# A change to a kernel

A Trainium2 kernel in raw Bass. Each change is traced through the code before it is run; then its result is given, and at the end why.

## The inputs

From the reference program:

~~~python
kernel_name = 'mk_xattn_seq_d2_seqx_r4_954af4'
~~~

The reference program's inputs, by name, type and shape:

~~~text
x: float32 [16, 256, 512]
ctx_2048: float32 [16, 256, 512]
mask_1x1xSxS2_fc1: float32 [1, 1, 256, 256]
mask_Bx1xSxS2_ff1: float32 [16, 1, 256, 256]
L0_xattn_ln1_s: float32 [512]
L0_xattn_ln1_b: float32 [512]
L0_xattn_w_qkv: float32 [512, 1536]
L0_xattn_b_qkv: float32 [1536]
L0_xattn_w_ao: float32 [512, 512]
L0_xattn_b_ao: float32 [512]
L0_xattn_ln2_s: float32 [512]
L0_xattn_ln2_b: float32 [512]
L0_xattn_w_q: float32 [512, 512]
L0_xattn_b_q: float32 [512]
L0_xattn_w_kv: float32 [512, 1024]
L0_xattn_b_kv: float32 [1024]
L0_xattn_w_co: float32 [512, 512]
L0_xattn_b_co: float32 [512]
L0_xattn_ln3_s: float32 [512]
L0_xattn_ln3_b: float32 [512]
L0_xattn_w1: float32 [512, 2048]
L0_xattn_b1: float32 [2048]
L0_xattn_w2: float32 [2048, 512]
L0_xattn_b2: float32 [512]
L1_xattn_ln1_w: float32 [512]
L1_xattn_ln1_b: float32 [512]
L1_xattn_ln2_w: float32 [512]
L1_xattn_ln2_b: float32 [512]
L1_xattn_maa_x: float32 [512]
L1_xattn_maa_w: float32 [512]
L1_xattn_maa_k: float32 [512]
L1_xattn_maa_v: float32 [512]
L1_xattn_maa_r: float32 [512]
L1_xattn_maa_g: float32 [512]
L1_xattn_maa_w1: float32 [512, 160]
L1_xattn_maa_w2: float32 [5, 32, 512]
L1_xattn_time_decay: float32 [512]
L1_xattn_decay_w1: float32 [512, 64]
L1_xattn_decay_w2: float32 [64, 512]
L1_xattn_faaaa: float32 [32, 16, 1]
L1_xattn_Wr: float32 [512, 512]
L1_xattn_Wk: float32 [512, 512]
L1_xattn_Wv: float32 [512, 512]
L1_xattn_Wg: float32 [512, 512]
L1_xattn_Wo: float32 [512, 512]
L1_xattn_gn_w: float32 [512]
L1_xattn_gn_b: float32 [512]
L1_xattn_fmaa_k: float32 [512]
L1_xattn_fmaa_r: float32 [512]
L1_xattn_fWk: float32 [512, 512]
L1_xattn_fWr: float32 [512, 512]
L1_xattn_fWv: float32 [512, 512]
~~~

## The kernel

This version passes the check below. Parts that the changes do not touch are left out, as marked.

~~~python
from contextlib import ExitStack
import numpy as np
from concourse import mybir
F32 = mybir.dt.float32
F32R = mybir.dt.float32r
ALU = mybir.AluOpType
ACT = mybir.ActivationFunctionType
AX = mybir.AxisListType.X
P = 128
B, T, C = 16, 256, 512
KC = C // P
TC = T // P
# ... lines 13 to 16 left out
RH, RS = 32, 16
DM, NMIX = 32, 5
DD = 64
# ... lines 20 to 27 left out
COL_AT, NCOL = {}, 0
for _name, _n in COLUMNS:
    COL_AT[_name] = NCOL
# ... lines 31 to 35 left out
        self.at = {name: i for i, (name, _, _) in enumerate(uses)}
        self.per = {}
        self.order = {}
        for name, _, reader in uses:
# ... lines 40 to 43 left out
    def emptied(self, it, name):
        per = self.per[self.reader(name)]
        return it * per + (per + self.order[name])
# ... lines 47 to 52 left out
    def before(self, it, name):
        here = self.at[name]
        same = [u for u in self.uses if u[1] == self.unit(name)]
        k = same.index(self.uses[here])
        last = same[k - 1]
        per = self.per[last[2]]
        return last[2], it * per + (self.order[last[0]] + (per if k else 0))
def col(cols, name, c):
    return cols[:, COL_AT[name] + c:COL_AT[name] + c + 1]
# ... lines 62 to 71 left out
        last = nc.vector.tensor_scalar(xhat[:, tc, :], x[:, tc, :], mv[:, tc, 0:1], rstd[:, tc:tc + 1],
                                       ALU.subtract, ALU.mult)
    return last
def attentions(nc, d, w, dsem):
# ... lines 76 to 81 left out
    AT = {"xb": 1, "root": 4, "stats": 4, "apply": 6}
# ... lines 83 to 87 left out
    units = Units([(name, i % 4, "act" if name in ("lnT0", "lnT1", "v0", "v1") else "dve")
                   for i, name in enumerate(name for n in range(NH) for name in FILLS.get(n, []))])
    with ExitStack() as ctx:
        def sb(name, *shape, dtype=F32):
            return ctx.enter_context(nc.sbuf_tensor(tag + name, list(shape), dtype))
        def split(name, *shape):
            return sb(name + "_high", *shape, dtype=F32R), sb(name + "_low", *shape, dtype=F32R)
        def sem(name):
            return ctx.enter_context(nc.semaphore(tag + name))
# ... lines 97 to 120 left out
        HALVES = [(name, i) for name in "kqvo" for i in range(2)]
# ... lines 122 to 132 left out
        row_loaded, x_loaded, xb_loaded = sem("row_loaded"), sem("x_loaded"), sem("xb_loaded")
# ... lines 134 to 136 left out
        emptied = {"act": sem("emptied_act"), "dve": sem("emptied_dve")}
        stats_ready, rstd_ready, xhat_ready = sem("stats_ready"), sem("rstd_ready"), sem("xhat_ready")
# ... lines 139 to 155 left out
        def first(k):
            return isinstance(k, int) and k == 0
# ... lines 158 to 191 left out
                def load_weight(name):
                    sp.dma_start(stage[name], matrix(name, SELF)).then_inc(weight_loaded[name], 16)
# ... lines 194 to 196 left out
                sp.dma_start(w["ident"][:, :], d["ident"]).then_inc(dsem["ident"], 16)
                sp.dma_start(w["cols"][:, :], d["cols"]).then_inc(dsem["cols"], 16)
# ... lines 199 to 291 left out
                sp.dma_start(x_in[:, :, :], x3_d[0]).then_inc(dsem["x_next"], 16)
# ... lines 293 to 311 left out
                def body(k, parts):
                    for n in range(NH):
                        if n == AT["xb"] and "lag" in parts:
                            pool.wait_ge(xb_loaded, 16 * k)
                            nc.gpsimd.tensor_tensor(xb[:, :, :], xb[:, :, :],
                                                    row_out[:, parts["lag"], :].unsqueeze(1).to_broadcast([P, TC, C]),
                                                    ALU.add).then_inc(xb_ready, 1)
                        kk, h = behind(k, n, 1)
                        if ("lag" if n < 1 else "attn") in parts:
                            pool.wait_ge(rsum_ready, head(kk, h))
                            nc.gpsimd.tensor_tensor(prob[:, h % 4, :, :], prob[:, h % 4, :, :],
                                                    rsums[:, h, :].unsqueeze(2).to_broadcast([P, TC, T]),
                                                    ALU.mult).then_inc(prob_ready, 1)
                        if n == AT["root"] and "front" in parts:
                            pool.wait_ge(stats_ready, k + 2)
                            nc.gpsimd.tensor_tensor(rstd[:, :], ve[:, :], w["neghalf"][:, :],
                                                    ALU.pow).then_inc(rstd_ready, 1)
                        for name, c in quarters_at(k, n, ("q", "v", "o")):
                            split_quarter(name, c, CROSS)
                    if isinstance(k, int) and k == -1:
                        for name in ("k", "v", "o"):
                            for c in range(KC):
                                split_quarter(name, c, SELF)
                        pool.wait_ge(row_loaded, 32)
# ... lines 336 to 338 left out
                act.wait_ge(dsem["cols"], 16)
# ... lines 340 to 454 left out
                        nc.vector.scalar_tensor_tensor(low, u[:, 0:T], col(w["cols"], bias[phase], i), high, ALU.add,
                                                       ALU.subtract).then_inc(emptied["dve"], 1)
# ... lines 457 to 499 left out
                pe.wait_ge(dsem["ident"], 16)
# ... lines 501 to 585 left out
def phase_b(nc, d, w, dsem):
    with ExitStack() as ctx:
        def sb(name, *shape, dtype=F32):
            return ctx.enter_context(nc.sbuf_tensor("b_" + name, list(shape), dtype))
        def split(name, *shape):
            return sb(name + "_high", *shape, dtype=F32R), sb(name + "_low", *shape, dtype=F32R)
        def sem(name):
            return ctx.enter_context(nc.semaphore("b_" + name))
        NU = FC // 2
        units = Units([(f"up{i}", i % 6, "act") for i in range(NU)] +
                      [("down0", 6, "dve"), ("lnT0", 2, "act"), ("lnT1", 3, "act"), ("down1", 7, "dve")])
# ... lines 597 to 612 left out
        row_loaded, x_loaded, x4_stored = sem("row_loaded"), sem("x_loaded"), sem("x4_stored")
# ... lines 614 to 616 left out
        emptied = {"act": sem("emptied_act"), "dve": sem("emptied_dve")}
        stats_ready, rstd_ready, xhat_ready = sem("stats_ready"), sem("rstd_ready"), sem("xhat_ready")
# ... lines 619 to 633 left out
        with nc.Block() as block:
            @block.sync
            def _(sp):
# ... lines 637 to 654 left out
                sp.dma_start(x_in[:, :, :], x4_d[0]).then_inc(dsem["x_next"], 16)
# ... lines 656 to 659 left out
            def _(pool):
                def inverse_deviation(k):
                    pool.wait_ge(stats_ready, k)
                    nc.gpsimd.tensor_tensor(rstd[:, :], ve[:, :], w["neghalf"][:, :], ALU.pow).then_inc(rstd_ready, 1)
                inverse_deviation(1)
                pool.wait_ge(row_loaded, 16)
                with pool.Fori(0, B - 1) as it:
                    pool.wait_ge(x_loaded, 32 * it + 48)
                    nc.gpsimd.tensor_tensor(xb[:, :, :], xb[:, :, :],
                                            row_b2[:, :].unsqueeze(1).to_broadcast([P, TC, C]),
                                            ALU.add).then_inc(xb_ready, 1)
                    inverse_deviation(it + 2)
                pool.wait_ge(x_loaded, 32 * B)
# ... lines 673 to 678 stand in the diff
                    for i in which:
                        act.wait_ge(weights_loaded[i % 4], 16 * (i // 4 + 1))
# ... lines 681 to 726 left out
            def _(dve):
                dve.sem_inc(emptied["dve"], 2 * units.per["dve"])
                def low_parts(which):
                    for i in which:
                        high, low = pieces[i][1]
# ... lines 732 to 739 stand in the diff
                def split_lnT(it):
                    for a in range(2):
                        dve.wait_ge(emptied["act"], units.emptied(it + 1, f"lnT{a}"))
                        high, low = [x[:, 2 * a:2 * a + 2, :] for x in ln_parts]
                        nc.vector.tensor_tensor(low, lnT[:, 2 * a:2 * a + 2, :], high, ALU.subtract).then_inc(ln_split, 1)
                def gelu(it):
                    for i in range(NU + 2):
                        if i < NU:
# ... lines 748 to 751 left out
                            nc.vector.tensor_tensor(s, s, h[:, i % 4, :, :], ALU.mult).then_inc(inner_ready, 1)
                        if 1 <= i <= NU:
# ... lines 754 to 756 left out
                            nc.vector.scalar_tensor_tensor(act2[:, j % 2, :, :], hh[:, j % 4, :, :], 1.0,
                                                           h[:, j % 4, :, :], ALU.add, ALU.mult).then_inc(gelu_ready, 1)
                        if i >= 2:
                            j = i - 2
                            dve.wait_ge(gelu_high, it * NU + (j + 1))
                            high, low = [x[:, 2 * j:2 * j + 2, :] for x in act_parts]
# ... lines 763 to 770 stand in the diff
                            dve.wait_ge(xb_ready, it + 1)
                            dve.wait_ge(x4_stored, 16 * it + 16)
                        dve.wait_ge(filled, units.filled(it + 1, name))
                        nc.vector.scalar_tensor_tensor(x4[:, tc, :], ps[:, units.unit(name), :], 0.5, xb[:, tc, :],
                                                       ALU.mult, ALU.add).then_inc(emptied["dve"], 1)
# ... lines 776 to 787 left out
            def _(pe):
# ... lines 789 to 808 left out
                def item(it, last):
                    pe.wait_ge(ln_split, 2 * it + 2)
                    for i in range(NU):
                        u = unit(it, f"up{i}").rearrange("p (a n) -> p a n", a=2)
                        for a in range(2):
                            at = (2 * i + a) * P
# ... lines 815 to 838 left out
                with pe.Fori(0, B - 1) as it:
                    item(it, False)
# ... lines 841 to 846 stand in the diff
    ADD_XA = (0, 0, 4, 7, 9)
    TOGETHER = {"mk0": "mw0", "mk1": "mw1", "mv0": "mr0", "mv1": "mr1", "dec20": "mg0", "dec21": "mg1"}
    MIX_AT = {"w": (0, 0), "k": (2 * DM, 0), "v": (2 * DM, 1), "r": (0, 2), "g": (0, 1)}
    DVE_READS = ("g", "mw", "mk", "mr", "mv", "mg", "o", "v", "kv")
# ... lines 851 to 856 stand in the diff
        return "dve" if name[:-1] in DVE_READS else "act"
    def table(fills):
        order = [name for n in range(RS) for piece in fills.get(n, ((), ())) for name in piece]
        return Units([(name, i % 4, reader_of(name)) for i, name in enumerate(order)])
    units, units_0 = table(FILLS), table(FILLS_0)
# ... lines 862 to 872 left out
    with ExitStack() as ctx:
        def sb(name, *shape, dtype=F32):
            return ctx.enter_context(nc.sbuf_tensor("c_" + name, list(shape), dtype))
        def sem(name):
            return ctx.enter_context(nc.semaphore("c_" + name))
        state1 = sb("state1", P, KC)
        xaT = sb("xaT", P, KC, T + 1)
        sx = sb("sx", P, KC, T)
        xmix = sb("xmix", P, 2, KC, T)
# ... lines 882 to 885 left out
        kT, rT = sb("kT", P, 2, KC, T), sb("rT", P, 2, KC, T)
# ... lines 887 to 891 left out
        S = sb("S", P, 4, KC, T)
# ... lines 893 to 896 left out
        yT, rkT, sxc, kkT = b0, b0, b0, b0
# ... lines 898 to 902 left out
        norm = {n: (sb(n + "_stats", P, TC, 6), sb(n + "_mv", P, TC, 2), sb(n + "_ve", P, TC), sb(n + "_rstd", P, TC),
# ... lines 904 to 910 left out
        same_in = sb("same_in", P, P)
        centre = sb("centre", P, P)
# ... lines 913 to 919 stand in the diff
        ps = ctx.enter_context(nc.psum_tensor("c_ps", [P, 4, 2 * T], F32))
        weights_loaded = {n: sem(n + "_loaded") for n in WEIGHTS_C}
        consts_loaded, mix2_loaded = sem("consts_loaded"), sem("mix2_loaded")
# ... lines 923 to 925 left out
        bias_filled, bias_ready = sem("bias_filled"), sem("bias_ready")
        x_loaded, x5_loaded, s0_loaded, out_stored = sem("x_loaded"), sem("x5_loaded"), sem("s0_loaded"), sem("out_stored")
        filled = sem("filled")
        emptied = {"act": sem("emptied_act"), "dve": sem("emptied_dve")}
        stats_ready = {n: sem(n + "_stats_ready") for n in norm}
        rstd_ready = {n: sem(n + "_rstd_ready") for n in norm}
        xhat_ready = {n: sem(n + "_xhat_ready") for n in norm}
        sx_ready, xxx_scaled, xxx_ready = sem("sx_ready"), sem("xxx_scaled"), sem("xxx_ready")
        xj_ready, rk_ready, vh_ready, vl_ready = sem("xj_ready"), sem("rk_ready"), sem("vh_ready"), sem("vl_ready")
        upper_moved, v_stacked = sem("upper_moved"), sem("v_stacked")
        th_ready, g_used = sem("th_ready"), sem("g_used")
        w_ready, vb_filled, scanned = sem("w_ready"), sem("vb_filled"), sem("scanned")
# ... lines 938 to 948 left out
        def pair(x, i):
            return x[:, 2 * i:2 * i + 2, :]
        def flat(x):
            return x.rearrange("p c n -> p (c n)")
# ... lines 953 to 956 left out
        def first(k):
            return isinstance(k, int) and k == 0
        def step_of(k, name):
            return LN1_AT[name] if name in LN1_AT and isinstance(k, int) and k == -1 else AT[name]
        def after_front(k):
            return isinstance(k, int) and k >= B - 1
        def before(k, start):
            return isinstance(k, int) and k < start
# ... lines 965 to 971 stand in the diff
                body(k, ("wkv", "back", "front", "ln1", "norm", "t"), 1)
                body(k + 1, ("wkv", "back", "front", "ln1", "norm", "t"), 0)
            body(B - 3, ("wkv", "back", "front", "ln1", "norm", "t"), 1)
            body(B - 2, ("wkv", "back", "front"), 0)
            body(B - 1, ("wkv", "back"), 1)
            body(B, ("back",), 0)
        with nc.Block() as block:
            @block.sync
            def _(sp):
                sp.sem_inc(out_stored, 16)
                def load_front(s):
                    if isinstance(s, int) and s == 0:
                        sp.sem_inc(x_loaded, 16)
                    else:
                        sp.dma_start(x_in[:, :, :], x_d[s]).then_inc(x_loaded, 16)
                    sp.dma_start(state1[:, :], d["state_cols"][s][:, 1, :]).then_inc(x_loaded, 16)
                def load_s0(s, par):
                    sp.dma_start(s0[:, par, :, :], d["s0"][s]).then_inc(s0_loaded, 16)
                def load_weight(n):
                    dst = mix2[DD:2 * DD, 2, :] if n == "decay_w2" else w[n][0:P]
                    if n == "Wv":
                        dst = g2T[:, :, :, :].rearrange("p a (c b) n -> p (a c) (b n)", b=2)
                    sp.dma_start(dst, d[n]).then_inc(weights_loaded[n], 16)
                load_weight("maa_w1")
                load_front(0)
                for j in range(NMIX):
                    row, place = MIX_AT["wkvrg"[j]]
# ... lines 999 to 1012 stand in the diff
                load_s0(0, 0)
                for n in ("Wg", "Wo", "fWk", "fWr", "fWv"):
                    load_weight(n)
# ... lines 1016 to 1026 left out
                def body(k, parts, par):
                    if "back" in parts:
                        sp.wait_ge(out_stored, 16 * k)
                        sp.dma_start(x5[:, :, :], x_d[k - 1]).then_inc(x5_loaded, 16)
                        sp.dma_start(state0[:, :], d["state_cols"][k - 1][:, 0, :]).then_inc(x5_loaded, 16)
                    if "front" in parts and not before(k, 0):
                        if not first(k):
                            sp.wait_ge(z_ready, k * RS)
                        load_s0(k + 1, 1 - par)
                    if "ln1" in parts and not before(k, 0):
                        sp.wait_ge(emptied["act"], units.emptied(k + 1, "xaT1"))
                        load_front(k + 2)
                    if "front" in parts:
                        stack_v(k + 1, 1 - par)
                    if "back" in parts:
                        if last(k):
                            for i in range(TC):
                                sp.wait_ge(out_ready, k + i)
                                sp.dma_start(out_d[k - 1][:, i, :], x5[:, i, :]).then_inc(out_stored, 16)
                            return
                        sp.wait_ge(out_ready, k)
                        sp.dma_start(out_d[k - 1], x5[:, :, :]).then_inc(out_stored, 16)
# ... lines 1049 to 1051 left out
            def _(pool):
# ... lines 1053 to 1060 left out
                def inverse_deviation(name, count):
                    _, mv, ve, rstd, shift = norm[name]
                    pool.wait_ge(stats_ready[name], count)
                    nc.gpsimd.tensor_tensor(rstd[:, :], ve[:, :], neghalf[:, :], ALU.pow)
                    nc.gpsimd.drain()
                    nc.gpsimd.tensor_tensor(shift[:, :], shift[:, :], rstd[:, :], ALU.mult).then_inc(rstd_ready[name], 1)
                def add_xa(k, name):
                    pool.wait_ge(emptied["dve"], table_of(k).emptied(k + 2, "m" + name + "1"))
                    xj = xmix[:, (MIX.index(name) + 1) % 2, :, :]
# ... lines 1070 to 1083 left out
                def back(k, n, other):
# ... lines 1085 to 1101 left out
                    if n == AT["out"]:
                        pool.wait_ge(gated_ready, k)
                        nc.gpsimd.tensor_tensor(x5[:, :, :], x5[:, :, :], by_token(rrt), ALU.add).then_inc(out_ready, 1)
                def shifted(transposed):
                    pool.wait_ge(emptied["act"], transposed)
                    nc.gpsimd.tensor_tensor(sx[:, :, :], xaT[:, :, 0:T], xaT[:, :, 1:T + 1],
                                            ALU.subtract).then_inc(sx_ready, 1)
                def add_x(count):
                    pool.wait_ge(xxx_scaled, count)
                    nc.gpsimd.tensor_tensor(xmix[:, 0, :, :], xmix[:, 0, :, :], xaT[:, :, 1:T + 1],
                                            ALU.add).then_inc(xxx_ready, 1)
                def body(k, parts, par):
                    for n in range(RS):
                        if "wkv" in parts:
                            pool.wait_ge(scanned, half(k, n, 1))
                            nc.gpsimd.tensor_tensor(S[:, n % 4, :, :], S[:, n % 4, :, :], rT[:, par, :, :],
# ... lines 1118 to 1138 stand in the diff
                act.wait_ge(zeros_ready, 1)
                act.sem_inc(emptied["act"], units.per["act"])
                def constants():
                    act.wait_ge(consts_loaded, 16)
                    nc.scalar.copy(gather[:, 24:32], same_in[:, :].rearrange("p (h j) -> p h j", j=RS)[:, :, 0])
                    by_place = w["ident"][:, :].rearrange("p (h o i) -> p i o h", o=4, i=4)
                    for i in range(4):
                        nc.scalar.copy(perm[:, 0, 32 * i:32 * i + 32].rearrange("p (o h) -> p o h", o=4), by_place[:, i, :, :])
                    for i in range(4):
                        nc.scalar.copy(perm[:, 1, 32 * i:32 * i + 32].rearrange("p (o h) -> p o h", o=4),
                                       by_place[:, (i + 2) % 4, :, :])
                    for c in range(KC):
                        op = nc.scalar.activation(same_u[:, c, :].rearrange("p (j h) -> p j h", j=RS),
# ... lines 1152 to 1157 stand in the diff
                    act.wait_ge(weights_loaded["Wv"], 16)
                    staged = g2T[:, :, :, :].rearrange("p a (c b) n -> p (a c) (b n)", b=2)
                    for m in range(KC):
                        for i in range(4):
                            at = m * P + 32 * ((i + 2 * (m // 2)) % 4)
                            op = nc.scalar.copy(
                                w["Wv"][:, :, at:at + 32].rearrange("p c (o h) -> p c o h", o=4),
                                staged[:, :, m * P:(m + 1) * P].rearrange("p c (h o i) -> p c i o h", o=4, i=4)[:, :, i, :, :])
                    op.then_inc(wv_ready, 1)
                def halve_fwv():
                    act.wait_ge(weights_loaded["fWv"], 16)
                    nc.scalar.activation(flat(w["fWv"]), flat(w["fWv"]), ACT.Copy, scale=0.5).then_inc(fwv_ready, 1)
                def normalise(name, src, dst):
                    _, _, _, rstd, shift = norm[name]
                    for tc in range(TC):
                        op = nc.scalar.activation(dst[:, tc, :], src[:, tc, :], ACT.Identity, bias=shift[:, tc:tc + 1],
                                                  scale=rstd[:, tc:tc + 1])
                    op.then_inc(xhat_ready[name], 1)
# ... lines 1176 to 1181 left out
                def move(k, name, par):
# ... lines 1183 to 1188 left out
                    if what == "g":
                        to = par if i else other
# ... lines 1191 to 1201 left out
                    elif what == "t":
                        for j, n in enumerate("wkvrg"):
                            row, place = MIX_AT[n]
# ... lines 1205 to 1255 left out
                def scale_x(count):
                    act.wait_ge(sx_ready, count)
                    for c in range(KC):
                        op = nc.scalar.activation(xmix[:, 0, c, :], sx[:, c, :], ACT.Copy, scale=col(w["cols"], "maa_x", c))
                    op.then_inc(xxx_scaled, 1)
# ... lines 1261 to 1267 left out
                def body(k, parts, par):
                    for n in range(RS):
                        if n > 0:
                            take(k, fills_of(k, n - 1)[1], parts, par)
                        if n == AT["root"] and "back" in parts:
                            act.wait_ge(gvar_ready, k)
                            nc.scalar.activation(grstd[:, :], gvar[:, :], ACT.Sqrt).then_inc(gsqrt_ready, 1)
                        if n == AT["ln2_norm"] and "back" in parts:
                            act.wait_ge(rstd_ready["ln2"], k)
                            normalise("ln2", x5, by_token(xhat))
                        for at, x, mix in ((AT["scale_k"], xk2, "fmaa_k"), (AT["scale_r"], xr2, "fmaa_r")):
                            if n == at and "back" in parts and not last(k):
                                if x is xk2:
                                    act.wait_ge(sxc_ready, k)
                                for c in range(KC):
# ... lines 1283 to 1305 stand in the diff
                    low, high = [w["ident"][:, i * 64:(i + 1) * 64].unsqueeze(2).to_broadcast([P, 64, RS]) for i in range(2)]
                    nc.vector.tensor_tensor(spread[:, :, :].rearrange("p a (h s) -> p (a h) s", s=RS), low, high, ALU.add)
                    nc.vector.drain()
                    dve.sem_inc(centre_ready, 1)
                def begin_norm(name, src, tc):
                    stats, mv, ve, _, shift = norm[name]
# ... lines 1312 to 1320 left out
                def read(k, name, par):
                    other = 1 - par
                    what, i = name[:-1], int(name[-1])
                    u, done = channels(k, name), emptied["dve"]
                    if what in ("mw", "mk", "mr", "mv", "mg"):
# ... lines 1326 to 1331 stand in the diff
                        nc.vector.scalar_tensor_tensor(pair(to, i), pair(to, i), 1.0, u, ALU.add, ALU.mult).then_inc(done, 1)
                    elif what == "v":
# ... lines 1334 to 1337 left out
                        nc.vector.tensor_tensor(pair(bonusT[:, other, :, :], i), u, pair(bonusT[:, other, :, :], i),
                                                ALU.mult).then_inc(done, 1)
# ... lines 1340 to 1370 left out
                def group_norm():
# ... lines 1372 to 1378 left out
                    nc.vector.tensor_tensor(grstd[:, :], grstd[:, :], gtmp[:, :], ALU.mult)
                    nc.vector.drain()
# ... lines 1381 to 1386 stand in the diff
                        nc.vector.tensor_tensor(zT[:, :, :], zT[:, :, :], g2T[:, other, :, :], ALU.mult).then_inc(g_used, 1)
                    if n == AT["sxc"]:
# ... lines 1389 to 1393 left out
                                op = nc.vector.scalar_tensor_tensor(x[:, c, :], sxc[:, c, :], col(w["cols"], mix, c),
                                                                    xcT[:, c, 1:T + 1], ALU.mult, ALU.add)
                            op.then_inc(mixed2, 1)
                def recur(k, n, i, par):
# ... lines 1398 to 1407 left out
                    nc.vector.tensor_tensor_scan(flat(pair(S[:, n % 4, :, :], i)), flat(pair(wT[:, par, :, :], i)), flat(x),
                                                 0.0, ALU.mult, ALU.add).then_inc(scanned, 1)
                def body(k, parts, par):
                    for n in range(RS):
                        if "wkv" in parts:
                            recur(k, n, 0, par)
                        if n == AT["y"] and "back" in parts:
                            dve.wait_ge(summed, k * (RS // 2))
                            nc.vector.tensor_tensor(yT[:, :, :], acc[:, :, :], bonusT[:, 1 - par, :, :],
                                                    ALU.add).then_inc(acc_read, 1)
                        if n == AT["variance"] and "back" in parts:
                            dve.wait_ge(sq_ready, k)
                            nc.vector.reduce_sum(gvar[:, :], by_token(sq).rearrange("p t (h s) -> p (t h) s", s=RS), axis=AX)
                            nc.vector.drain()
# ... lines 1422 to 1427 stand in the diff
                            dve.wait_ge(gsqrt_ready, k)
                            nc.vector.reciprocal(grstd[:, :], grstd[:, :]).then_inc(gdev_ready, 1)
                            if last(k):
                                group_norm()
                        take(k, fills_of(k, n)[0], parts, par)
# ... lines 1433 to 1442 stand in the diff
                    if isinstance(k, int) and k == -2:
                        constants()
# ... lines 1445 to 1452 stand in the diff
                    for i in range(2):
                        op = nc.tensor.matmul(acc[:, 0, i * P:(i + 1) * P], perm[:, i, :], centre[:, :], start=True, stop=True)
                    op.then_inc(centred_filled, 1)
# ... lines 1456 to 1463 left out
                        op = nc.tensor.transpose(out[:, tc * P:(tc + 1) * P], src[:, tc, c * P:(c + 1) * P], w["ident"][:, :])
# ... lines 1465 to 1483 left out
                def fill(k, name, other):
# ... lines 1485 to 1497 stand in the diff
                        for to, n0, n in ((0, 0, P), (1, P, NMIX * DM - P)):
                            for c in range(KC):
# ... lines 1500 to 1506 stand in the diff
                    elif what == "bonus":
                        pe.wait_ge(rk_ready, k + 2)
# ... lines 1509 to 1537 left out
                def few_rows(k, name, a):
                    c = 2 * int(name[-1]) + a
                    row, place = (DD, 2) if name[:-1] == "dec2" else MIX_AT[name[1]]
                    if name[:-1] == "dec2":
                        rows, moving = DD, decT[:, :]
                    else:
                        rows, moving = DM + 1, tT[:, place, :]
                    return nc.tensor.matmul(channels(k, name)[:, a, :], mix2[row:row + rows, place, c * P:(c + 1) * P],
                                            moving[row:row + rows, :], start=True, stop=True)
# ... lines 1547 to 1553 stand in the diff
                    few_rows(k, name, 0)
                    few_rows(k, second, 0)
# ... lines 1556 to 1570 left out
                def broadcast_v(k, n, i, par):
# ... lines 1572 to 1576 left out
                    place, slab = n % 2 * 4 + n // 4, (n % 4 // 2 + i) % 2
                    nc.tensor.matmul(pair(vb, i), spread[:, place, :], pair(vhl[:, par, slab, :, :], i),
                                     start=True, stop=True).then_inc(vb_filled, 1)
                def sum_states(k, j):
# ... lines 1581 to 1583 left out
                    for n in (j, j + 1):
                        for i in range(2):
                            tile, o = (n + 2 * i) % 4, n // 4
                            op = nc.tensor.matmul(pair(acc, i)[32 * tile:32 * tile + 32, :, :],
                                                  gather[:, 24 - 8 * o:56 - 8 * o], pair(S[:, n % 4, :, :], i),
                                                  start=(o == 0), stop=(o == 3))
# ... lines 1590 to 1595 stand in the diff
                            if n == 1:
                                sum_states(k - 1, RS - 2)
                            else:
                                sum_states(k, n - 3)
                        take(k, fills_of(k, n)[0], parts, par)
# ... lines 1601 to 1608 stand in the diff
             "fWr": (KC, C), "fWv": (KC, C)}
def build_program(nc, d, out):
    with ExitStack() as ctx:
        def sb(name, *shape):
            return ctx.enter_context(nc.sbuf_tensor("w_" + name, list(shape), F32))
        w = {"ident": sb("ident", P, P), "cols": sb("cols", P, NCOL), "neghalf": sb("neghalf", P, TC)}
        w["x_in"] = sb("x_in", P, TC, C)
        dsem = {n: ctx.enter_context(nc.semaphore("loaded_" + n)) for n in ("ident", "cols", "x_next")}
# ... lines 1617 to 1619 left out
        attentions(nc, d, w, dsem)
        phase_b(nc, d, w, dsem)
        phase_c(nc, d, out, w, dsem)
def kernel(**inputs):
# ... lines 1624 to 1640 left out
    mix2 = [L1["maa_w2"][:4].reshape(P, C), np.zeros((P, C), np.float32)]
    mix2[1][:DM] = L1["maa_w2"][4]
    mix2 = np.stack(mix2, axis=1)
# ... lines 1644 to 1672 left out
~~~

## The check

Each version is built for the chip and then run in the instruction-level simulator with its race detector on. The run must end, and the outputs must be finite and agree with the reference within bounds. A version can fail by a data race, a semaphore race, a deadlock, NaN or inf, wrong values, a read of memory that it has not written, or a refusal by the build. The simulator fills memory that was never written with NaN and refuses most reads of bytes that still belong to an earlier tile.

## Change 1, to the kernel above

~~~diff
--- before.py
+++ after.py
@@ -673,6 +673,7 @@
                 nc.gpsimd.tensor_tensor(xb[:, :, :], xb[:, :, :],
                                         row_b2[:, :].unsqueeze(1).to_broadcast([P, TC, C]),
                                         ALU.add).then_inc(xb_ready, 1)
+                inverse_deviation(B + 1)
             @block.scalar
             def _(act):
                 def high_parts(which):
@@ -732,8 +733,10 @@
                         dve.wait_ge(weight_high, i + 1)
                         nc.vector.tensor_tensor(low, stage(i), high, ALU.subtract).then_inc(weight_split, 1)
                 def normalise(s):
-                    dve.wait_ge(dsem["x_next"], 16)
-                    dve.wait_ge(x_loaded, 32 * s + 16)
+                    if isinstance(s, int):
+                        dve.wait_ge(dsem["x_next"], 32 if s == B else 16)
+                    if not isinstance(s, int) or s < B:
+                        dve.wait_ge(x_loaded, 32 * s + 16)
                     layernorm_stats(nc, x_in, stats, mv, ve).then_inc(stats_ready, 1)
                     dve.wait_ge(rstd_ready, s + 1)
                     layernorm_apply(nc, x_in, mv, rstd, x_in).then_inc(xhat_ready, 1)
@@ -763,8 +766,7 @@
                             nc.vector.tensor_tensor(low, act2[:, j % 2, :, :], high, ALU.subtract).then_inc(gelu_split, 1)
                 def item(it, last):
                     gelu(it)
-                    if not last:
-                        normalise(it + 1)
+                    normalise(it + 1)
                     for tc in range(TC):
                         name = f"down{tc}"
                         if tc == 0:
@@ -841,6 +843,7 @@
                 item(B - 1, True)
 def phase_c(nc, d, out, w, dsem):
     MIX = ("w", "k", "r", "v", "g")
+    MIX_0 = ("k", "w", "r", "v", "g")
     FILLS = {0: (["g1", "mw0", "mk0"], ["mw1", "mk1"]), 1: ([], ["y0", "y1"]), 2: ([], ["k0"]), 3: ([], ["k1"]), 4: (["dec1", "zT0", "zT1", "mr0", "mv0"], ["mr1", "mv1"]), 5: ([], ["o0"]), 6: (["o1"], ["r0", "r1"]), 7: ([], []), 8: (["bonus0"], ["bonus1", "xcT0", "xcT1", "mg0", "dec20"]), 9: ([], ["v0"]), 10: (["v1"], ["mg1", "dec21"]), 11: (["kk0"], ["kk1"]), 12: (["rr0"], ["rr1", "xaT0", "xaT1"]), 13: ([], ["g0"]), 14: (["kv0"], []), 15: (["kv1"], ["t"])}
     FILLS_0 = {0: (["g1"], ["Xt"]), 1: ([], ["mw0", "mk0"]), 2: (["mw1", "mk1"], []), 3: ([], ["dec1", "k0"]), 4: ([], ["k1"]), 5: ([], ["mr0", "mv0"]), 6: (["mr1", "mv1"], []), 7: ([], ["r0"]), 8: ([], ["r1"]), 9: (["y0", "y1"], ["v0"]), 10: (["bonus0"], ["bonus1", "mg0", "dec20"]), 11: (["v1"], ["mg1", "dec21"]), 12: (["zT1", "o0", "o1"], ["xcT0", "xcT1", "kk0", "kk1", "rr0", "rr1", "xaT0", "xaT1"]), 13: ([], ["g0"]), 14: (["kv0"], []), 15: (["kv1"], ["t"])}
     AT = {"y": 1, "variance": 2, "root": 2, "norm": 2, "gate": 3, "ln2_root": 6, "ln2_norm": 8, "sxc": 8, "scale_k": 9, "scale_r": 11, "add_k": 9, "add_r": 9, "out": 15, "ln1_stats": 11, "ln1_root": 10, "ln1_norm": 12, "sx": 12, "scale_x": 14, "add_x": 13, "rk": 6}
@@ -851,6 +854,7 @@
     PART_OF = {"g1": "wkv", "xaT0": "norm", "xaT1": "norm", "t": "t", "Xt": "t"}
     LN1_AT = {"ln1_stats": 5, "ln1_root": 5, "ln1_norm": 6}
     RK_0 = 8
+    KEEP = {-2: {14: 4}, -1: {2: 14, 6: 6, 8: 5}, B: {1: 8, 4: 20, 5: 8, 8: 16, 11: 20}}
     ADD_XA_0 = (2, 2, 6, 7, 12)
     PART_OF.update({n + i: "back" for n in ("y", "zT", "o", "xcT", "kk", "rr", "kv") for i in "01"})
     def reader_of(name):
@@ -913,7 +917,6 @@
         perm = sb("perm", P, 2, P)
         centred = sb("centred", P, 2, P)
         mix2 = sb("mix2", P, 3, C)
-        biases = sb("biases", KC * NMIX, P)
         w = {**w, **{n: sb(n, P, *shape) for n, shape in WEIGHTS_C.items() if n != "decay_w2"}}
         acc = ctx.enter_context(nc.psum_tensor("c_acc", [P, KC, T], F32))
         vb = ctx.enter_context(nc.psum_tensor("c_vb", [P, KC, T], F32))
@@ -965,7 +968,7 @@
         def last(k):
             return isinstance(k, int) and k == B
         def iterations(engine, body):
-            body(-2, ("ln1", "norm", "t"), 0)
+            body(-2, ("norm", "t"), 0)
             body(-1, ("front", "ln1", "norm"), 1)
             body(0, ("wkv", "front", "ln1", "norm", "t"), 0)
             with engine.Fori(1, B - 3, 2) as k:
@@ -999,14 +1002,9 @@
                     sp.dma_start(mix2[row:row + DM, place, :],
                                  d["maa_w2"][DM * j % P:DM * j % P + DM, DM * j // P, :]).then_inc(mix2_loaded, 16)
                 sp.dma_start(same_in[:, :], d["same_head"]).then_inc(consts_loaded, 16)
+                load_weight("Wk")
                 load_weight("decay_w1")
-                sp.wait_ge(bias_ready, 1)
-                for j in range(NMIX):
-                    row, place = MIX_AT["wkvrg"[j]]
-                    for c in range(KC):
-                        sp.dma_start(mix2[row + DM:row + DM + 1, place, c * P:(c + 1) * P],
-                                     biases[KC * j + c:KC * j + c + 1, :]).then_inc(mix2_loaded, 16)
-                for n in ("decay_w2", "Wk", "Wv", "Wr"):
+                for n in ("decay_w2", "Wv", "Wr"):
                     load_weight(n)
                 sp.wait_ge(emptied["act"], units.emptied(0, "xaT1"))
                 load_front(1)
@@ -1118,21 +1116,21 @@
                                                     ALU.mult).then_inc(z_ready, 1)
                         if "back" in parts:
                             back(k, n, 1 - par)
-                        if n == (RK_0 if first(k) else AT["rk"]) and "front" in parts:
+                        if n == (RK_0 if first(k) else AT["rk"]) and "front" in parts and not before(k, 0):
                             pool.wait_ge(emptied["act"], table_of(k).emptied(k + 2, "r1"))
                             nc.gpsimd.tensor_tensor(rkT[:, :, :], rT[:, 1 - par, :, :], kT[:, 1 - par, :, :],
                                                     ALU.mult).then_inc(rk_ready, 1)
-                        if "front" in parts:
+                        if "front" in parts and not before(k, 0):
                             for name, at in zip(MIX, ADD_XA_0 if first(k) else ADD_XA):
                                 if n == at:
                                     add_xa(k, name)
                         if "ln1" in parts and n == step_of(k, "ln1_root"):
-                            inverse_deviation("ln1", k + 3)
-                        if "norm" in parts:
+                            inverse_deviation("ln1", k + 2)
+                        if "norm" in parts and not before(k, -1):
                             if n == AT["sx"]:
                                 shifted(table_of(k).emptied(k + 2, "xaT1"))
                             if n == AT["add_x"]:
-                                add_x(k + 3)
+                                add_x(k + 2)
                 iterations(pool, body)
             @block.scalar
             def _(act):
@@ -1152,6 +1150,7 @@
                                                   same_in[:, :].rearrange("p (h j) -> p j h", j=RS), ACT.Copy,
                                                   scale=col(w["cols"], "faaaa", c))
                     op.then_inc(consts_ready, 1)
+                def take_centred():
                     act.wait_ge(centred_filled, 1)
                     nc.scalar.copy(flat(centred), acc[:, 0, :]).then_inc(centred_ready, 1)
                 def late_weights():
@@ -1283,23 +1282,31 @@
                                     op = nc.scalar.activation(x[:, c, :], sxc[:, c, :], ACT.Copy, scale=col(w["cols"], mix, c))
                                 op.then_inc(scaled2, 1)
                         if "ln1" in parts and n == step_of(k, "ln1_norm"):
-                            act.wait_ge(rstd_ready["ln1"], k + 3)
+                            act.wait_ge(rstd_ready["ln1"], k + 2)
                             normalise("ln1", x_in, x_in)
-                        if n == AT["scale_x"] and "norm" in parts:
-                            scale_x(k + 3)
+                        if n == AT["scale_x"] and "norm" in parts and not before(k, -1):
+                            scale_x(k + 2)
                         take(k, fills_of(k, n)[0], parts, par)
+                        if "front" in parts and before(k, 0) and n == 4:
+                            late_weights()
+                        if "front" in parts and before(k, 0) and n == 8:
+                            take_centred()
                     take(k, fills_of(k, RS - 1)[1], parts, par)
                     if isinstance(k, int) and k == -2:
                         constants()
-                        late_weights()
                     if isinstance(k, int) and k == -1:
                         halve_fwv()
                 iterations(act, body)
             @block.vector
             def _(dve):
                 dve.sem_inc(emptied["dve"], units.per["dve"])
-                dve.wait_ge(bias_filled, 1)
-                nc.vector.tensor_copy(biases[:, :], vb[0:KC * NMIX, 0, 0:P]).then_inc(bias_ready, 1)
+                def bias_rows(names, count):
+                    dve.wait_ge(bias_filled, count)
+                    for name in names:
+                        row, place = MIX_AT[name]
+                        src = (flat(acc) if place < 2 else flat(pair(vb, 0)))[row + DM:row + DM + 1, place % 2 * C:place % 2 * C + C]
+                        op = nc.vector.tensor_copy(mix2[row + DM:row + DM + 1, place, :], src)
+                    op.then_inc(bias_ready, 1)
                 def constants():
                     dve.wait_ge(consts_loaded, 16)
                     nc.vector.scalar_tensor_tensor(centre[:, :], same_in[:, :], -1.0 / RS, w["ident"][:, :], ALU.mult, ALU.add)
@@ -1326,6 +1333,11 @@
                         dve.wait_ge(filled, table_of(k).filled(k + 2, name))
                         slot = (MIX.index(what[1]) + 1) % 2
                         nc.vector.tensor_tensor(pair(xmix[:, slot, :, :], i), u, pair(sx, i), ALU.mult).then_inc(done, 1)
+                        if before(k, 0) and i == 1 and what != "mw":
+                            nc.vector.drain()
+                            for m in ("k", "w") if what == "mk" else what[1]:
+                                xj = xmix[:, (MIX.index(m) + 1) % 2, :, :]
+                                nc.vector.tensor_tensor(xj, xj, xaT[:, :, 1:T + 1], ALU.add).then_inc(xj_ready, 1)
                     elif what == "g":
                         to = g2T[:, par if i else other, :, :]
                         dve.wait_ge(th_ready, 2 * k + (2 if i else 3))
@@ -1381,6 +1393,17 @@
                     y = by_token(yc).rearrange("p t (h s) -> p (t h) s", s=RS)
                     nc.vector.tensor_tensor(y, y, grstd[:, :].unsqueeze(2).to_broadcast([P, NG, RS]),
                                             ALU.mult).then_inc(zn_ready, 1)
+                def first_shift(k):
+                    dve.wait_ge(emptied["act"], units.emptied(k + 2, "xaT1"))
+                    nc.vector.tensor_tensor(sx[:, :, :], xaT[:, :, 0:T], xaT[:, :, 1:T + 1], ALU.subtract)
+                    nc.vector.drain()
+                    for c in range(KC):
+                        op = nc.vector.scalar_tensor_tensor(xmix[:, 0, c, :], sx[:, c, :], col(w["cols"], "maa_x", c),
+                                                            xaT[:, c, 1:T + 1], ALU.mult, ALU.add)
+                    op.then_inc(xxx_ready, 1)
+                def first_rk(k):
+                    dve.wait_ge(emptied["act"], units.emptied(k + 2, "r1"))
+                    nc.vector.tensor_tensor(rkT[:, :, :], rT[:, 0, :, :], kT[:, 0, :, :], ALU.mult).then_inc(rk_ready, 1)
                 def last_mixes(k, n, other):
                     if n == AT["gate"]:
                         dve.wait_ge(emptied["act"], units.emptied(k + 2, "zT1"))
@@ -1422,6 +1445,13 @@
                             nc.vector.tensor_scalar(gvar[:, :], gvar[:, :], EPS, None, ALU.add).then_inc(gvar_ready, 1)
                         if n > 0:
                             take(k, fills_of(k, n - 1)[1], parts, par)
+                        if before(k, -1) and n == AT["sx"] + 1:
+                            first_shift(k)
+                            bias_rows("wk", 1)
+                        if before(k, 0) and "front" in parts and n == 4:
+                            bias_rows("rvg", 2)
+                        if before(k, 0) and "front" in parts and n == AT["rk"] + 1:
+                            first_rk(k)
                         if "wkv" in parts:
                             recur(k, n, 1, par)
                         if n == AT["variance"] and "back" in parts:
@@ -1433,10 +1463,7 @@
                         if last(k):
                             last_mixes(k, n, 1 - par)
                         if "ln1" in parts and n == step_of(k, "ln1_stats"):
-                            if before(k, -1):
-                                dve.wait_ge(dsem["x_next"], 32)
-                            else:
-                                dve.wait_ge(x_loaded, 32 * k + 96)
+                            dve.wait_ge(x_loaded, 32 * k + 96)
                             for tc in range(TC):
                                 begin_norm("ln1", x_in, tc)
                     take(k, fills_of(k, RS - 1)[1], parts, par)
@@ -1445,8 +1472,17 @@
                 iterations(dve, body)
             @block.tensor
             def _(pe):
-                nc.tensor.transpose(vb[0:KC * NMIX, 0, 0:P], w["cols"][:, COL_AT["maa_w"]:COL_AT["maa_w"] + KC * NMIX],
-                                    w["ident"][:, :]).then_inc(bias_filled, 1)
+                def bias_rows(names):
+                    for name in names:
+                        row, place = MIX_AT[name]
+                        to = (flat(acc) if place < 2 else flat(pair(vb, 0)))[row + DM:row + DM + 1, place % 2 * C:place % 2 * C + C]
+                        for c in range(KC):
+                            op = nc.tensor.matmul(to[:, c * P:(c + 1) * P], col(w["cols"], "maa_" + name, c), w["ident"][:, :],
+                                                  start=True, stop=True)
+                    op.then_inc(bias_filled, 1)
+                def keep_clock(n):
+                    for _ in range(n):
+                        nc.tensor.matmul(vb[:, 2, 0:P], w["ident"][:, :], w["ident"][:, :], start=True, stop=True)
                 def constants():
                     pe.wait_ge(consts_ready, 1)
                     pe.wait_ge(centre_ready, 1)
@@ -1485,13 +1521,14 @@
                     what, i = (name[:-1], int(name[-1])) if name not in ("t", "Xt") else ("t", 0)
                     u = channels(k, name)
                     if what in ("g", "k", "r", "v"):
-                        m = MIX.index(what)
+                        m = (MIX_0 if before(k, 0) else MIX).index(what)
                         pe.wait_ge(xj_ready, NMIX * k + (m + 1 if name == "g1" else NMIX + m + 1))
                         if what == "v":
                             pe.wait_ge(wv_ready, 1)
                         op = project(k, name, weights("W" + what), xmix[:, (m + 1) % 2, :, :])
                     elif what == "xaT":
-                        pe.wait_ge(xhat_ready["ln1"], k + 3)
+                        if not before(k, -1):
+                            pe.wait_ge(xhat_ready["ln1"], k + 2)
                         op = to_channel_layout(k, name, x_in)
                     elif what == "t":
                         pe.wait_ge(xxx_ready, k + 3 if name == "t" else 2)
@@ -1500,7 +1537,7 @@
                                 op = nc.tensor.matmul(u[0:n, to, :], weights("maa_w1")[:, c, n0:n0 + n],
                                                       xmix[:, 0, c, :], start=(c == 0), stop=(c == KC - 1))
                     elif name == "dec1":
-                        pe.wait_ge(xj_ready, NMIX * k + (NMIX + 1))
+                        pe.wait_ge(xj_ready, NMIX * k + (NMIX + (MIX_0 if before(k, 0) else MIX).index("w") + 1))
                         for c in range(KC):
                             op = nc.tensor.matmul(u[DD:2 * DD, 0, :], weights("decay_w1")[:, c, :], xmix[:, 1, c, :],
                                                   start=(c == 0), stop=(c == KC - 1))
@@ -1547,7 +1584,10 @@
                 def fill_together(k, name, second):
                     if name == "mw0":
                         pe.wait_ge(emptied["act"], units_0.emptied(k + 2, "Xt") if first(k) else units.emptied(k + 1, "t"))
-                        pe.wait_ge(mix2_loaded, 16 * NMIX * (KC + 1))
+                        pe.wait_ge(mix2_loaded, 16 * NMIX)
+                        pe.wait_ge(bias_ready, 1)
+                    if name == "mr0" and before(k, 0):
+                        pe.wait_ge(bias_ready, 2)
                     if second == "dec20":
                         pe.wait_ge(emptied["act"], table_of(k).emptied(k + 2, "dec1"))
                         weights("decay_w2")
@@ -1590,6 +1630,14 @@
                     op.then_inc(summed, 1)
                 def body(k, parts, par):
                     for n in range(RS):
+                        if before(k, -1) and n == AT["sx"] + 1:
+                            bias_rows("wk")
+                        if before(k, 0) and "front" in parts and n == 0:
+                            bias_rows("rvg")
+                        if last(k) and n == 1:
+                            pe.wait_ge(scanned, k * 2 * RS)
+                        if before(k, 0) or last(k):
+                            keep_clock(KEEP[k].get(n, 0))
                         if "wkv" in parts:
                             broadcast_v(k, n, 0, par)
                         if n % 2 and (n == 1 and "back" in parts or n > 1 and "wkv" in parts):
@@ -1601,8 +1649,8 @@
                         if "wkv" in parts:
                             broadcast_v(k, n, 1, par)
                         take(k, fills_of(k, n)[1], parts, par)
-                    if isinstance(k, int) and k == -2:
-                        constants()
+                        if "front" in parts and before(k, 0) and n == 4:
+                            constants()
                 iterations(pe, body)
 WEIGHTS_C = {"maa_w1": (KC, NMIX * DM), "decay_w1": (KC, DD), "decay_w2": (C,), "Wk": (KC, C),
              "Wr": (KC, C), "Wv": (KC, C), "Wg": (KC, C), "Wo": (KC, C), "fWk": (KC, C),
~~~

### Trace

1. Hunks in order.
 - Phase B pool: one more `inverse_deviation(B + 1)`.
 - Phase B vector: `normalise` waits reworked, and `item` always normalises `it + 1`. Touches `x_in`, `stats_ready`, `rstd_ready`, `x_next`.
 - Phase C tables: `MIX_0`, `KEEP`; `biases` removed; body(-2) loses "ln1".
 - Sync: bias DMAs and their `bias_ready` wait removed, `Wk` earlier.
 - Pool: rk, add_xa, shift and add_x skipped in the first bodies; counts drop from k+3 to k+2.
 - Scalar: `take_centred` split off, `late_weights` moved to k=-1, n=4.
 - Vector: `bias_rows`, xj adds, `first_shift`, `first_rk`.
 - Tensor: `bias_rows` into acc/vb, `keep_clock` into `vb[:, 2, 0:P]`, `constants` moved to k=-1, n=4, new `bias_ready` waits.

2. Phase B counts. `normalise(0)` needs x_next 16 and x_loaded 16. A loop trip has a register s, so it waits only for `32 * s + 16`. `item(B - 1, True)` calls `normalise(16)` with an int: x_next 32, no x_loaded wait. The x_next increments are `x3_d[0]` (16) and `x4_d[0]` (32). stats_ready reaches 17. Pool has done counts 1 and 2..16 in its loop, then `inverse_deviation(B + 1)` waits 17 and gives rstd_ready 17, which DVE awaits. Counts match.

3. Can `normalise(16)` wait for ever? It precedes the last `down` reads. If SP started the `x4_d[0]` load only after the last store, there would be a cycle. The load needs item 0's store and `x_in` free; lines 637 to 654 are left out and a few SP lines follow the load. The printed code shows no such cycle. Pool runs its final xb add before count 17, and DVE's `xb_ready` wait comes after `normalise`, so these two do not block each other.

4. Is `x_in` normalised for phase C? DVE writes it in place. Phase C's xaT fill at k=-2 has no wait (`if not before(k, -1)`), so it rests on the end of phase B's Block, on which reuse of phase B's buffers rests already. The first `load_front(1)` overwrites `x_in` only after emptied xaT1 of pass 0. DVE's `32 * k + 96` at k=-1 is 64: load_front(0) gives 32 (with the `sem_inc`), load_front(1) gives 32. ln1 then counts 1 at k=-1 in stats_ready, rstd_ready and xhat_ready, and every wait is k+2 = 1.

5. Shift counts. `first_shift` runs at k=-2, n=13, after ACT moved xaT1. It writes sx, drains, writes `xmix[:, 0]` and makes xxx_ready 1. `t` at k=-2 waits k+3 = 1. At k=-1 pool makes sx_ready 1, ACT waits k+2 = 1, pool waits xxx_scaled 1, and xxx_ready becomes 2, which `Xt` awaits. At k=0 `t` waits 3. Pool's increment follows xaT1 of k=-1, which PE fills after `t` of k=-2, so the two incrementers are ordered.

6. xj order at k=-1. DVE reads mw1 then mk1; after mk1 it drains and adds k, then w. After mr1 it adds r, after mv1 v, after mg1 g. `MIX_0 = ("k","w","r","v","g")`: k waits 1, dec1 waits 0 + 2, r 3, v 4, g0 5. At k=0 g1 waits 0 + 5. Slots: w, r, g use 1; k, v use 0. dec1 is filled before mr0, k1 before mv0, r1 before mg0, v1 (n=10) before pool's sx_ready, so each overwrite follows its reader through `filled` or the xaT1 chain.

7. Does pool's `shifted` at k=-1 overwrite sx while DVE reads mg1? Pool formerly also waited on emptied mg1 in `add_xa`. It now waits on ACT's xaT1. ACT's xaT write must itself follow the last xj add, which reads xaT; that wait lies in left-out lines. Since the old pool add was the same kind of reader counted by xj_ready, and DVE's fifth increment follows mg1's sx read, any such wait by xj_ready also covers sx. No printed line contradicts it.

8. Bias matmuls. Stationary `col` is [128,1], moving ident is [128,128], so out[0,n] = cols[n,c], as the old transpose gave. Outputs lie at partition 32 or 96, both legal column tiles by the Trainium skill's tensor engine page. Banks: w and k in acc bank 0, v and g in acc bank 1, r in vb bank 0. `start=True` clears bits, not data, so four starts in one bank are harmless. DVE copies partition 32 to 32 and 96 to 96 of mix2, fp32. These rows are not in the DMA ranges `row:row + DM`; decay_w2 takes rows 64..127 of place 2, r's bias row 32.

9. Waits for the bias rows: "wk" is filled and copied at k=-2, n=13, and mw0 waits bias_ready 1. "rvg" is filled at k=-1, n=0, copied at DVE n=4 before its mr0 read; PE's mr0 waits 2. TOGETHER passes the first name as `name` ("mw0" is tested so already), hence "mr0" is met. No cycle.

10. PE `constants` at k=-1, n=4 writes acc bank 0. DVE's read of it ended before bias_ready 1, which PE met at n=0. perm and centre are made at the end of k=-2. ACT's `take_centred` at n=8 reads it; PE next writes acc in `sum_states(0, 0)` at k=0, n=3, after waiting for `Xt` emptied by ACT at mw0 (n=1), later on ACT's FIFO. same_u for bonus0 (n=8) follows consts_ready at n=4.

11. `late_weights` at ACT n=4 reads g2T as a stage. g0's write by DVE waits th_ready, which ACT raises at n=13 or later. v0 at n=9 waits wv_ready. SP loads Wv with no wait ahead of it.

12. `first_rk` at DVE n=7 waits ACT's r1 (PE n=6), reads parity 0 as pool's `1 - par` did, and gives rk_ready 1 for bonus0's k+2 = 1.

13. `keep_clock` writes vb bank 1. At k=-2 and -1 nothing reads that bank (r uses bank 0). At k=16, n=1, PE first waits `scanned` 16 · 32 = 512, all scans. The last scan needs an S slot freed by n=11, summed in k=15, so this wait ends. KEEP[16] starts at n=1; n=0 gives 0.

14. Weighing: no fault follows from the printed lines. The riskiest new access is `keep_clock`'s unguarded write to vb at k=16, closed by `pe.wait_ge(scanned, k * 2 * RS)`; next is `normalise(B)`, whose cycle would need unseen SP lines. The forecast is a pass.

Verdict before the run: it passes the check (chance of passing: 77 in 100).

### Result

The version failed with a data race.

~~~text
RaceCondition: Single-core race (core 0)
READ(c_xmix) without proper synchronization with prior op WRITE(c_xmix) which is DVE instruction #4608, but this READ is only synchronized with DVE instructions through #4607.
Prior Instruction I-9147 : DVE TensorTensor out=[dt.float32@c_xmix_set+1024:[[2048, 128], [1, 1024]]] in=[dt.float32@c_xmix_set+1024:[[2048, 128], [1, 1024]], dt.float32@c_xaT_set+1:[[1028, 128], [257, 4], [1, 256]]] op=AluOpType.add  update:S[c_xj_ready]++1
Current Instruction I-11232 :  PE Matmult wait:S[c_Wk_loaded]>=16 out=[dt.float32@c_ps_set+1536:[[2048, 128], [1, 256]]] in=[dt.float32@c_xmix_set+1024:[[2048, 128], [1, 256]], dt.float32@c_Wk_set:[[2048, 128], [1, 128]]] start_tensor_calc=True stop_tensor_calc=False tile_size=(128, 128) tile_position=(0, 0) 
~~~

## Trying a fix

The message pairs DVE's add into `c_xmix` offset 1024, slot 1 (each slot holds 1024 elements), with PE's `Wk` matmul reading slot 1. At k=-1 DVE adds k, then w; `MIX.index("w")` is 0, so instruction #4608 is the w add in slot 1. The k add, #4607, is in slot 0. In `fill`, the change took `m` from `MIX_0`, where k is 0. That makes the wait `NMIX * k + NMIX + m + 1` a correct 1, covering #4607, but the unchanged operand `xmix[:, (m + 1) % 2, :, :]` now selects slot 1: w's data, its add unawaited. Step 6 checked the slots with `MIX` only. Arrival order and slot need separate indices. Waiting for both adds would still project the wrong tensor. The `dec1` operand already fixes slot 1.

~~~diff
--- before.py
+++ after.py
@@ -1526,5 +1526,5 @@
                         if what == "v":
                             pe.wait_ge(wv_ready, 1)
-                        op = project(k, name, weights("W" + what), xmix[:, (m + 1) % 2, :, :])
+                        op = project(k, name, weights("W" + what), xmix[:, (MIX.index(what) + 1) % 2, :, :])
                     elif what == "xaT":
                         if not before(k, -1):
~~~

The k projection now reads slot 0, whose add is the first `xj_ready` increment it awaits. Its `mv0` overwrite follows the projection through `filled`. The r, v and g indices agree in both tuples, and `dec1` keeps slot 1 with a wait of 2. No count or buffer changes. The remaining risk is a second fault behind the first, chiefly `shifted` overwriting `sx` against DVE's `mg1` read, which rests on a left-out wait. A pass is likely. Chance of passing: 82 in 100.

The patched version passed the check.

The pass confirms that the race is gone, that the outputs are within bounds, and that no second fault shows under this check, the `sx` risk included, though its left-out wait stays unseen. The patched version was not run on a chip. The patch cures the fault: `Wk` now multiplies the k mix. It adds no wait, gives up no overlap and keeps the whole change; the printed code shows no other place to mend.

## Why change 1 failed

An order of arrival and a place in a buffer are two facts. The semaphore count must follow the order of the increments, and the slot must follow the index with which the writer chose it.

Before the change, `m = MIX.index(what)` served both rightly: k waited for the second increment and read slot (1 + 1) % 2 = 0, where its mix lay. The change made DVE add k before w; `MIX_0` lists that new order, but the writers still pick each slot by `MIX`.

A chip would be harmed: by the code, at k=-1 `Wk` would multiply slot 1, never the k mix, whichever of that read and the w add came first (not run).

The trace in hindsight. Step 6 went wrong. It states "Slots: w, r, g use 1; k, v use 0", which is the `MIX` map that the DVE writers use, and took it to hold for the PE reader as well. It used `MIX_0` only for the counts, which are right, and never evaluated the operand of `op = project(...)`, a context line of the hunk that changed `m`.

The overwrite argument "k1 before mv0" took k's reader to be in slot 0; the order is true, and the argument holds in the patched version. So the statement of step 14 that "no fault follows from the printed lines" is false as well: it ranked `keep_clock` as the riskiest access, while the faulty read, which is printed, was passed over.

To carry over. When a change gives an index variable a new order so that a semaphore count fits, evaluate every other use of that variable, buffer slots above all, against the slot that the writer computes.
